# A change to a kernel

A Trainium2 kernel in raw Bass. Each change is traced through the code before it is run; then its result is given, and at the end why.

## The inputs

The reference program's inputs, by name, type and shape:

~~~text
x: float32 [8, 2048, 128]
adj: float32 [8, 2048, 2048]
nodemask: int32 [8, 2048]
L0_gnn_kernel: float32 [128, 128]
L1_gnn_Wr1: float32 [128, 128]
L1_gnn_Wx1: float32 [128, 128]
L1_gnn_b1: float32 [128]
L1_gnn_g1: float32 [128]
L1_gnn_be1: float32 [128]
L1_gnn_Wr2: float32 [128, 128]
L1_gnn_Wx2: float32 [128, 128]
L1_gnn_b2: float32 [128]
L1_gnn_g2: float32 [128]
L1_gnn_be2: float32 [128]
L1_gnn_Wr3: float32 [128, 128]
L1_gnn_Wx3: float32 [128, 128]
L1_gnn_b3: float32 [128]
L1_gnn_g3: float32 [128]
L1_gnn_be3: float32 [128]
L1_gnn_Wl: float32 [384, 128]
L1_gnn_bl: float32 [128]
~~~

## The kernel

This version passes the check below. Parts that the changes do not touch are left out, as marked.

~~~python
import concourse.bass as bass
from concourse import mybir
from contextlib import ExitStack
ALU = mybir.AluOpType
ACT = mybir.ActivationFunctionType
AX = mybir.AxisListType
F32 = mybir.dt.float32
F16 = mybir.dt.float16
U8 = mybir.dt.uint8
I8 = mybir.dt.int8
I32 = mybir.dt.int32
P = 128
ROUND2 = 1.5 * 2.0 ** 24
CODE = 8192.0
def row(buf, gp, q, lo, hi):
    return buf[:, bass.ds(gp * 2 + q, 1), lo:hi].rearrange("p a c -> p (a c)")
def rows4(t):
    return t[:].rearrange("p (a c) -> p a c", a=4)
def over_columns(t, n, width=P):
    return t.rearrange("p (g o) -> p g o", o=1).broadcast_to([P, n, width])
def over_blocks(t, n):
    return t.rearrange("p (o c) -> p o c", o=1).broadcast_to([P, n, t.shape[1]])
def dilate(nc, adj, adj_t, mask, x, x_diag, params, keep, removed_cols, u_dram, maskv):
    G, N, _ = adj.shape
    NB = N // P
    NQ = N // 512
    HB = NB // 2
    RING = 3
    TRING = 3
    assert G == N // P // 2
    AWAY = 3
    LAG = 2
    with ExitStack() as ctx:
        def sb(name, shape, dt):
            return ctx.enter_context(nc.sbuf_tensor(name, shape, dt))
        def ps(name, shape, dt):
            return ctx.enter_context(nc.psum_tensor(name, shape, dt))
        def sem(name):
            return ctx.enter_context(nc.semaphore(name))
# ... lines 40 to 122 left out
        def dist_count(t):
            return 2 * min(t, (NB - 1) * G) + max(0, t - (NB - 1) * G)
        def half_sums(u):
            return [("sum", u // 2, (u % 2) * HB + j) for j in range(HB)]
        reads = {(-1, 0): [("sign", 0, g) for g in range(G)]}
        for b in range(NB):
# ... lines 129 to 136 left out
        def sign_count(b, g):
            return first_read[b - 1, 0] + g + 1
        def agg_t(h):
            return tile_ring[:, (h + 1) * NB % TRING, :]
        def copies(b):
            cut = b + 1
            return [(i, lo, hi, kept) for i in range(2)
                    for lo, hi, kept in ((i * HB, min(cut, (i + 1) * HB), True), (max(cut, i * HB), (i + 1) * HB, False))
                    if lo < hi]
        def copied(t, half=0):
            b, g = divmod(t, G)
            return (G * sum(len(copies(i)) for i in range(b)) + (g * len(copies(b)) if g else 0)
                    + (sum(c[0] < half for c in copies(b)) if half else 0))
        def join_count(t):
            return max(0, min(t, 2 * G) - G) + 2 * max(0, t - 2 * G)
        def stores(b):
            return sum((i >= 1) + (i + 2 < NB) for i in range(b)) * G
        block = ctx.enter_context(nc.Block())
        def wait(eng, s, value):
            if value > 0:
                eng.wait_ge(s, value)
        @block.sync
        def _(sp):
            sp.dma_start(maski[:], mask).then_inc(mask_in, 16)
            def load_reads(key, some=slice(None)):
                for i, (kind, m, n) in list(enumerate(reads[key]))[some]:
                    t = first_read[key] + i
                    rows, g = (m, n) if kind == "sign" else (n, m)
                    wait(sp, adj_read, t - RING + 1)
                    sp.dma_start(adj_ring[:, t % RING, :], adj[g, rows * P:(rows + 1) * P, :]).then_inc(adj_in[t % RING], 16)
            load_reads((-1, 0))
            sp.dma_start(w0[:], params[:, 0, :]).then_inc(params_in, 16)
            sp.dma_start(diag[:], x_diag).then_inc(params_in, 16)
            for b in range(NB):
                if 1 <= b < NB - 1:
                    sp.wait_ge(cols_stored, 16 * stores(b))
                    wait(sp, joined, join_count(b * G))
                    sp.dma_start(removed_in[(b + 1) % 2][:, :, 0:b * P],
                                 removed_cols[:, (b + 1) * P:(b + 2) * P, 0:b * P].rearrange("g p c -> p g c")
                                 ).then_inc(removed_loaded, 16)
                load_reads((b, 0))
                if b % 2 == 0:
                    wait(sp, u_ready, b // 2)
                    sp.dma_start(xin[:], x[b // 2]).then_inc(x_in, 16)
                for j in range(HB):
                    t = b * HB + j
                    rows = (b % 2) * HB + j
                    wait(sp, tile_used, t - TRING + 1)
                    if rows == 0:
                        wait(sp, w0_done, b // 2 * NQ)
                    sp.dma_start(tile_ring[:, t % TRING, :], adj_t[b // 2, rows * P:(rows + 1) * P, :]).then_inc(tile_in[t % TRING], 16)
                    load_reads((b, 1), slice(j, j + 1))
        @block.gpsimd
        def _(pool):
            nc.gpsimd.memset(ident[:], 0.0).then_inc(consts, 1)
            nc.gpsimd.memset(above[:], 1.0).then_inc(consts, 1)
            nc.gpsimd.memset(ones[:], 1.0).then_inc(consts, 1)
            nc.gpsimd.memset(onesf[:], 1.0).then_inc(consts, 1)
            pool.wait_ge(consts, 4)
            nc.gpsimd.affine_select(out=ident[:], in_=ident[:], compare_op=ALU.not_equal, fill=1.0, base=0,
                                    pattern=[[-1, P]], channel_multiplier=1).then_inc(consts, 1)
            nc.gpsimd.affine_select(out=above[:], in_=above[:], compare_op=ALU.is_gt, fill=0.0, base=0,
                                    pattern=[[1, P]], channel_multiplier=-1).then_inc(consts, 1)
            def store_own(b):
                lo = b * P
                pool.wait_ge(own_kept, b + 1)
                pool.dma_start(keep[:, lo:lo + P, lo:lo + P].rearrange("g p c -> p g c"), keep_own[:]).then_inc(own_stored, 16)
            for b in range(NB):
# ... lines 205 to 207 left out
                for g in range(G):
                    t = b * G + g
                    pool.wait_ge(aways, t + 1)
                    nc.gpsimd.tensor_copy(own_gone[:, g, :], away[:, t % AWAY, lo:lo + P]).then_inc(own_saved, 1)
                    if b >= 1:
                        r = t - G
                        pool.wait_ge(joined, join_count(t + 1))
                        wait(pool, rows_stored[r % 2], 16 * (r // 2))
                        nc.gpsimd.tensor_scalar(keep_row[:, r % 2, 0:lo], away[:, t % AWAY, 0:lo], -1.0, 1.0,
                                                ALU.mult, ALU.add).then_inc(rows_ready, 1)
                        pool.wait_ge(rows_ready, r + 1)
                        pool.dma_start(keep[g, lo:lo + P, 0:lo], keep_row[:, r % 2, 0:lo]).then_inc(rows_stored[r % 2], 16)
                    if g == 0 and b % 2 == 0:
# ... lines 221 to 223 left out
                        wait(pool, u_stored, 16 * h)
                        nc.gpsimd.tensor_tensor(ybuf[:], xin[:], over_columns(dinv[:, h, :], NB), ALU.mult).then_inc(y_ready, 1)
                    t = b * HB + g
                    rows = (b % 2) * HB + g
                    pool.wait_ge(tile_in[t % TRING], 16 * (t // TRING + 1))
                    own_cols = tile_ring[:, t % TRING, rows * P:(rows + 1) * P]
                    nc.gpsimd.affine_select(out=own_cols, in_=own_cols, compare_op=ALU.not_equal, fill=1.0, base=0,
                                            pattern=[[-1, P]], channel_multiplier=1).then_inc(tile_ready, 1)
                h = b // 2
                if b % 2 == 1:
                    pool.wait_ge(relu_ready, (h + 1) * NB)
                    nc.gpsimd.tensor_tensor(ybuf[:], ybuf[:], xin[:], ALU.add).then_inc(u_ready, 1)
                    pool.wait_ge(u_ready, h + 1)
                    pool.dma_start(u_dram[h], ybuf[:]).then_inc(u_stored, 16)
# ... lines 238 to 243 left out
        def _(act):
# ... lines 245 to 260 left out
            for b in range(NB):
# ... lines 262 to 267 left out
                W = (b + 1) * P
# ... lines 269 to 312 left out
            def turn_own(b):
                pe.wait_ge(own_ready, b + 1)
                for g in range(G):
                    mm = pe.transpose(turned_own[:, g, :], own[b % 2][:, g, :], ident[:])
                mm.then_inc(own_turned, 1)
# ... lines 318 to 368 left out
        def _(dve):
            steps = [0]
            def then(ins):
                steps[0] += 1
                ins.then_inc(step, 1)
                dve.wait_ge(step, steps[0])
            def begin(ins):
                steps[0] += 1
                ins.then_inc(step, 1)
# ... lines 378 to 387 left out
            def bc(t):
                return over_columns(t[:], G)
            def scan(g, cols, m, start):
                width = cols.stop - cols.start
                v.tensor_tensor_scan(rank[:, g, cols], ones[:].broadcast_to([P, width]), m[:, g, cols], start,
                                     ALU.mult, ALU.add).then_inc(step, 1)
                steps[0] += 1
            def own_cols(b):
                dve.wait_ge(adj_read, sign_count(b, G - 1))
                v.tensor_copy(own[b % 2][:], member[b % 2][:, :, b * P:(b + 1) * P]).then_inc(own_ready, 1)
            def take_out(b, g):
                if b >= 2:
                    before = slice(0, (b - 1) * P)
                    m = member[b % 2]
                    dve.wait_ge(removed_loaded, 16 * (b - 1))
                    v.tensor_tensor(m[:, g, before], m[:, g, before], removed_in[b % 2][:, g, before], ALU.is_gt).then_inc(lower, 1)
            def first_ranks(b, g):
                wait(dve, aways, (b - 1) * G + g + 1)
                scan(g, slice(b * P, N), member[b % 2], 0.0)
                if b >= 2:
                    dve.wait_ge(lower, (b - 2) * G + g + 1)
                    scan(g, slice(0, (b - 1) * P), member[b % 2], 0.0)
            def keep_own_cols(b):
                dve.wait_ge(cols_ready, copied((b + 1) * G))
                dve.wait_ge(own_saved, (b + 1) * G)
                wait(dve, own_stored, 16 * b)
                v.scalar_tensor_tensor(keep_own[:], own_gone[:], 0.0, cols_out[:, b, :, :], ALU.is_equal,
                                       ALU.mult).then_inc(own_kept, 1)
# ... lines 416 to 418 left out
            for b in range(NB):
# ... lines 420 to 447 left out
                with dve.While(lambda: dve.snap(still) != 0):
                    done = dve.snap(rounds)
                    K = 13
                    k = [0]
                    def start(ins):
                        k[0] += 1
                        ins.then_inc(in_round, 1)
                    def link(ins):
                        start(ins)
                        dve.wait_ge(in_round, done * K + k[0])
# ... lines 458 to 529 left out
def passes(nc, adj_t, params, keep_dram, u_dram, maskv, x1_dram, r_dram, out):
    G, N, _ = adj_t.shape
    NB = N // P
    NQ = N // 512
    RING = 7
    KRING = 6
    PASSES = 3
    DELAY = 4
    DVE_DEG = (1, 4, 7, 10, 13)
    LAST = PASSES * G
    with ExitStack() as ctx:
        def sb(name, shape, dt=F32):
            return ctx.enter_context(nc.sbuf_tensor(name, shape, dt))
        def sem(name):
            return ctx.enter_context(nc.semaphore(name))
        ring = sb("ring", [P, RING, N])
        keep = sb("keep", [P, KRING, N], U8)
        y = sb("y", [P, G, NB, P])
        hbuf = [sb(f"hbuf{i}", [P, NB, P]) for i in range(2)]
        h_t = [sb(f"h_t{i}", [P, NB, P]) for i in range(2)]
        agg_t = sb("agg_t2", [P, N])
        obuf = sb("obuf", [P, NB, P])
        x1_buf = sb("x1_buf", [P, NB, P])
        deg_pool = [y[:, i].rearrange("p a c -> p (a c)") for i in (0, 1)]
        deg_dve = [y[:, i].rearrange("p a c -> p (a c)") for i in (2, 3)]
        w = sb("w", [P, 19, P])
        ident = sb("identf", [P, P])
        ones = sb("ones_f", [P, P])
        sums = sb("sums", [P, 2, 512])
        gain = sb("gain", [P, P])
        shift = sb("shift", [P, P])
        mean = sb("mean", [P, P])
        var = sb("var", [P, P])
        gain_col = sb("gain_col", [P, 1])
        shift_col = sb("shift_col", [P, 1])
        deg_inv = sb("deg_inv", [P, G, NB])
        mask2 = sb("mask2", [P, NB, G])
        ln_neg_mean = sb("ln_neg_mean", [P, NB])
        share = (obuf, x1_buf)
        centred_sq = [ring[:, i, :] for i in range(2)]
        ln_var = sb("ln_var", [P, NB])
        ln_scale = sb("ln_scale", [P, NB])
        ln_bias = sb("ln_bias", [P, NB])
        squares = sb("squares", [P, NB])
        norm = sb("norm", [P, NB])
        acc = [ctx.enter_context(nc.psum_tensor(f"acc2{i}", [P, 512], F32)) for i in range(NQ)]
        pe_a = [ctx.enter_context(nc.psum_tensor(f"pe_a{i}", [P, 512], F32)) for i in range(2)]
        pe_x = [ctx.enter_context(nc.psum_tensor(f"pe_x{i}", [P, 512], F32)) for i in range(2)]
        bias_row = [w[:, i, :] for i in (2, 5, 8)]
        gains = [w[:, i, :] for i in (9, 15, 17)]
        shifts = [w[:, i, :] for i in (10, 16, 18)]
        bl = w[:, 11, :]
        consts = sem("c_consts")
        params_in = sem("c_params_in")
        h_in = [sem(f"h_in{i}") for i in range(2)]
        tile_in = [sem(f"c_tile_in{i}") for i in range(RING)]
        keep_in = [sem(f"keep_in{i}") for i in range(KRING // 2)]
        masked = sem("masked")
        deg_added_pool = sem("deg_added_pool")
        deg_added_dve = sem("deg_added_dve")
        deg_done = sem("deg_done")
        deg_read = sem("deg_read")
        step = sem("c_step")
        pool_step = sem("c_pool_step")
        act_step = sem("c_act_step")
        summed = sem("summed")
        bn_var = sem("bn_var")
        bn_root = sem("bn_root")
        bn_ready = sem("bn_ready")
        bn_turned = sem("bn_turned")
        bn_cols = sem("bn_cols")
        ln_mean_ready = sem("ln_mean_ready")
        ln_squared = sem("ln_squared")
        ln_var_ready = sem("ln_var_ready")
        ln_root = sem("ln_root")
        ln_scale_ready = sem("ln_scale_ready")
        ln_done = sem("ln_done")
        share_taken = sem("share_taken")
        share_added = sem("share_added")
        centred = sem("centred")
        squares_ready = sem("squares_ready")
        squares_added = sem("squares_added")
        x1_stored = [sem(f"x1_stored{i}") for i in range(2)]
        x1_in = sem("x1_in")
        x1_added = sem("x1_added")
        h_ready = sem("h_ready")
        h_turned = sem("h_turned")
        h_t_ready = sem("h_t_ready")
        y_done = sem("y_done")
        y_read = sem("y_read")
        tile_used = sem("c_tile_used")
        agg_ready = sem("c_agg_ready")
        out_done = sem("out_done")
        out_read = sem("out_read")
        out_ready = sem("out_ready")
        norm_root = sem("norm_root")
        norm_ready = sem("norm_ready")
        r_ready = sem("r_ready")
        r_squared = sem("r_squared")
        r_summed = sem("r_summed")
        r_stored = sem("r_stored")
        out_scaled = sem("out_scaled")
        out_stored = sem("out_stored")
        block = ctx.enter_context(nc.Block())
        def wait(eng, s, value):
            if value > 0:
                eng.wait_ge(s, value)
        def deg_count(t, by_dve):
            return sum((i % NB in DVE_DEG) == by_dve for i in range(min(t, G * NB)))
        def tile(t):
            return ring[:, t % RING, :]
        def r_squares(n):
            return x1_buf[:].rearrange("p a c -> p (a c)") if n < 2 * G else agg_t[:]
        @block.sync
        def _(sp):
            sp.dma_start(w[:], params[:, 1:20, :]).then_inc(params_in, 16)
            for n in range(LAST):
                g = n % G
                for j in range(NB):
                    t = n * NB + j
                    rows = slice(j * P, (j + 1) * P)
                    wait(sp, tile_used, t - RING + 1)
                    wait(sp, deg_added_pool, deg_count(t - RING + 1, False))
                    wait(sp, deg_added_dve, deg_count(t - RING + 1, True))
                    sp.dma_start(tile(t), adj_t[g, rows, :]).then_inc(tile_in[t % RING], 16)
                    if j % 2 == 0:
                        wait(sp, masked, t - KRING + 2)
                        sp.dma_start(keep[:, t % KRING:t % KRING + 2, :],
                                     keep_dram[g, j * P:(j + 2) * P, :].rearrange("(a p) c -> p a c", p=P)
                                     ).then_inc(keep_in[t // 2 % (KRING // 2)], 16)
                    if j == 5 and n >= 2 * G:
                        wait(sp, x1_added, g)
                        if g == 0:
                            sp.wait_ge(r_summed, 2 * 2 * G * NQ)
                            for i in range(2):
                                sp.wait_ge(x1_stored[i], 16 * G // 2)
                        sp.dma_start(x1_buf[:], x1_dram[g]).then_inc(x1_in, 16)
        @block.gpsimd
        def _(pool):
            nc.gpsimd.memset(ident[:], 0.0).then_inc(consts, 1)
            nc.gpsimd.memset(ones[:], 1.0).then_inc(consts, 1)
            pool.wait_ge(consts, 2)
            nc.gpsimd.affine_select(out=ident[:], in_=ident[:], compare_op=ALU.not_equal, fill=1.0, base=0,
                                    pattern=[[-1, P]], channel_multiplier=1).then_inc(consts, 1)
            steps = [0]
            def then(ins):
                steps[0] += 1
                ins.then_inc(pool_step, 1)
                pool.wait_ge(pool_step, steps[0])
            def add_sums(n, q):
                if q == 0:
                    pool.wait_ge(r_ready, (n + 1) * NB)
                    pool.wait_ge(r_squared, n + 1)
                cols = slice(512 * q, 512 * q + 512)
                r = obuf[:, 4 * q:4 * q + 4, :].rearrange("p a c -> p (a c)")
                nc.gpsimd.tensor_tensor(sums[:, 0, :], sums[:, 0, :], r, ALU.add).then_inc(r_summed, 1)
                nc.gpsimd.tensor_tensor(sums[:, 1, :], sums[:, 1, :], r_squares(n)[:, cols], ALU.add).then_inc(r_summed, 1)
                pool.wait_ge(r_summed, 2 * (n * NQ + q + 1))
            for n in range(LAST):
                p, g = divmod(n, G)
                if g == 0:
                    wait(pool, summed, p)
                    then(nc.gpsimd.memset(sums[:], 0.0))
                for j in range(NB):
                    t = n * NB + j
                    if p == 0 and j not in DVE_DEG:
                        pool.wait_ge(masked, t + 1)
                        if j == 0:
                            wait(pool, deg_done, n - 1)
                            nc.gpsimd.tensor_copy(deg_pool[n % 2], tile(t)).then_inc(deg_added_pool, 1)
                        else:
                            pool.wait_ge(deg_added_pool, deg_count(t, False))
                            nc.gpsimd.tensor_tensor(deg_pool[n % 2], deg_pool[n % 2], tile(t), ALU.add).then_inc(deg_added_pool, 1)
                    if g > 0 and 10 <= j < 10 + NQ:
                        add_sums(n - 1, j - 10)
                if g == G - 1:
                    for q in range(NQ):
                        add_sums(n, q)
            for g in range(G):
                pool.wait_ge(ln_scale_ready, G + g + 1)
                nc.gpsimd.tensor_tensor(y[:, g], y[:, g], over_columns(ln_scale[:], NB), ALU.mult).then_inc(out_scaled, 1)
                pool.wait_ge(out_scaled, g + 1)
                pool.dma_start(out[g], y[:, g]).then_inc(out_stored, 16)
            pool.wait_ge(out_stored, 16 * G)
        @block.scalar
        def _(act):
            steps = [0]
            def load_h(n):
                wait(act, tile_used, min(n - 1, LAST) * NB)
                wait(act, h_turned, (n - 1) * NQ)
                if n >= 2:
                    act.wait_ge(x1_stored[n % 2], 16 * min(n // 2, G // 2))
                if n >= G:
                    act.wait_ge(r_stored, 16 * (n - G + 1))
                src = u_dram if n < G else r_dram
                act.dma_start(hbuf[n % 2][:], src[n % G]).then_inc(h_in[n % 2], 16)
            def turn(n):
                for q in range(NQ):
                    act.wait_ge(h_turned, n * NQ + q + 1)
                    if q == 0 and n >= 2:
                        act.wait_ge(out_done, min(n - 1, LAST) * NQ)
                        wait(act, y_done, (n - 1 - G) * NQ)
                    src = rows4(pe_a[q % 2])
                    dst = h_t[n % 2][:, 4 * q:4 * q + 4, :]
                    if n < LAST:
                        nc.scalar.activation(dst, src, ACT.Copy).then_inc(h_t_ready, 1)
                    else:
                        nc.scalar.activation(dst, src, ACT.Identity, scale=gain_col[:], bias=shift_col[:]).then_inc(h_t_ready, 1)
            def ln_squares(n):
                act.wait_ge(ln_mean_ready, n + 1)
                wait(act, r_summed, 2 * (n - 2) * NQ)
                for i in range(NB):
                    nc.scalar.activation(x1_buf[:, i, :], hbuf[n % 2][:, i, :], ACT.Square, bias=ln_neg_mean[:, i:i + 1],
                                         accum_out=ln_var[:, i:i + 1]).then_inc(ln_squared, 1)
                act.wait_ge(ln_var_ready, n + 1)
                nc.scalar.activation(ln_scale[:], ln_var[:], ACT.Sqrt).then_inc(ln_root, 1)
            def ln_apply(n):
                act.wait_ge(ln_scale_ready, n + 1)
                for i in range(NB):
                    nc.scalar.activation(hbuf[n % 2][:, i, :], hbuf[n % 2][:, i, :], ACT.Identity, scale=ln_scale[:, i:i + 1],
                                         bias=ln_bias[:, i:i + 1]).then_inc(ln_done, 1)
                store_x1(n)
            def store_x1(n):
                act.wait_ge(ln_done, (n + 1) * NB)
                act.dma_start(x1_dram[n], hbuf[n % 2][:]).then_inc(x1_stored[n % 2], 16)
            def norm_squares(n):
                act.wait_ge(out_ready, n + 1)
                act.wait_ge(out_done, (n + 1) * NQ)
                for i in range(NB):
                    nc.scalar.activation(agg_t[:, i * P:(i + 1) * P], obuf[:, i, :], ACT.Square,
                                         accum_out=squares[:, i:i + 1]).then_inc(act_step, 1)
                steps[0] += NB
                act.wait_ge(act_step, steps[0])
                nc.scalar.activation(norm[:], squares[:], ACT.Sqrt).then_inc(norm_root, 1)
            def norm_apply(n):
                act.wait_ge(norm_ready, n + 1)
                for i in range(NB):
                    nc.scalar.activation(obuf[:, i, :], obuf[:, i, :], ACT.Relu, scale=norm[:, i:i + 1]).then_inc(r_ready, 1)
                act.wait_ge(r_ready, (n + 1) * NB)
                act.dma_start(r_dram[n % G], obuf[:]).then_inc(r_stored, 16)
                nc.scalar.activation(r_squares(n), obuf[:].rearrange("p a c -> p (a c)"), ACT.Square).then_inc(r_squared, 1)
            def bn(p):
                act.wait_ge(bn_var, p)
                nc.scalar.activation(var[:], var[:], ACT.Sqrt).then_inc(bn_root, 1)
            load_h(0)
            load_h(1)
            ln_squares(0)
            ln_apply(0)
            turn(0)
            for n in range(LAST):
                p, g = divmod(n, G)
                if g == 0 and p > 0:
                    bn(p)
                    turn(n)
                if p == 0 and g + 1 < G:
                    ln_squares(n + 1)
                if g > 0:
                    norm_squares(n - 1)
                if g > 0:
                    norm_apply(n - 1)
                if p == 0 and g + 1 < G:
                    ln_apply(n + 1)
                act.wait_ge(tile_used, (n + 1) * NB)
                if n > 2 * G:
                    act.wait_ge(r_summed, 2 * n * NQ)
                for q in range(NQ):
                    nc.scalar.activation(agg_t[:, 512 * q:512 * q + 512], acc[q][:], ACT.Copy).then_inc(agg_ready, 1)
                load_h(n + 2)
                if g + 1 < G:
                    turn(n + 1)
                if g == G - 1:
                    norm_squares(n)
                    norm_apply(n)
            bn(PASSES)
            act.wait_ge(bn_cols, 1)
            def take_share(g):
                if g == 0:
                    act.wait_ge(x1_added, G)
                    act.wait_ge(r_stored, 16 * LAST)
                    act.wait_ge(r_summed, 2 * LAST * NQ)
                if g >= 2:
                    act.wait_ge(share_added, g - 1)
                for i in range(NB):
                    q, a = divmod(i, 4)
                    if a == 0:
                        act.wait_ge(y_done, (2 * G + g) * NQ + q + 1)
                    nc.scalar.activation(share[g % 2][:, i, :], pe_x[q % 2][:, a * P:(a + 1) * P], ACT.Copy,
                                         scale=mask2[:, i, g:g + 1]).then_inc(share_taken, 1)
            def root(g):
                act.wait_ge(ln_var_ready, G + g + 1)
                nc.scalar.activation(ln_scale[:], ln_var[:], ACT.Sqrt).then_inc(ln_root, 1)
            turn(LAST)
            take_share(0)
            load_h(LAST + 2)
            turn(LAST + 1)
            for g in range(G):
                if g + 1 < G:
                    take_share(g + 1)
                if g + 3 < G:
                    load_h(LAST + g + 3)
                if g + 2 < G:
                    turn(LAST + g + 2)
                act.wait_ge(centred, g + 1)
                wait(act, squares_added, g - 1)
                nc.scalar.activation(centred_sq[g % 2], y[:, g].rearrange("p a c -> p (a c)"), ACT.Square).then_inc(squares_ready, 1)
                if g > 0:
                    root(g - 1)
            root(G - 1)
            for i in range(2):
                act.wait_ge(x1_stored[i], 16 * G // 2)
        @block.tensor
        def _(pe):
            pe.wait_ge(consts, 3)
            pe.wait_ge(params_in, 16)
            def batch_sums(p):
                pe.wait_ge(r_summed, 2 * p * G * NQ)
                pe.wait_ge(out_read, p * G * NQ)
                for i in range(2):
                    for a in range(4):
                        mm = pe.matmul(pe_x[0][:, i * P:(i + 1) * P], ones[:], sums[:, i, a * P:(a + 1) * P],
                                       start=(a == 0), stop=(a == 3))
                mm.then_inc(summed, 1)
            def turn_h(n):
                if n < G:
                    pe.wait_ge(ln_done, (n + 1) * NB)
                elif n < LAST:
                    pe.wait_ge(h_ready, n - G + 1)
                else:
                    pe.wait_ge(h_in[n % 2], 16 * (n // 2 + 1))
                for q in range(NQ):
                    wait(pe, h_t_ready, n * NQ + q - 1)
                    wait(pe, out_read, min(n if n % G == 0 else n - 1, LAST) * NQ)
                    for a in range(4):
                        mm = pe.transpose(pe_a[q % 2][:, a * P:(a + 1) * P], hbuf[n % 2][:, 4 * q + a, :], ident[:])
                    mm.then_inc(h_turned, 1)
            def wl_share(n):
                wl = w[:, 12 + n // G - 1, :]
                m = n - G
                for q in range(NQ):
                    pe.wait_ge(h_t_ready, n * NQ + q + 1)
                    wait(pe, y_read, min(m * NQ + q - 1, 2 * G * NQ))
                    if n >= LAST:
                        wait(pe, share_taken, 4 * ((n - LAST) * NQ + q - 1))
                    for a in range(4):
                        mm = pe.matmul(pe_x[q % 2][:, a * P:(a + 1) * P], h_t[n % 2][:, 4 * q + a, :], wl, start=True, stop=True)
                    mm.then_inc(y_done, 1)
            def degrees(n):
                pe.wait_ge(deg_added_pool, deg_count((n + 1) * NB, False))
                pe.wait_ge(deg_added_dve, deg_count((n + 1) * NB, True))
                wait(pe, out_read, n * NQ)
                pe.wait_ge(h_t_ready, min(n + 2, G) * NQ)
                for i in range(NB):
                    cols = slice(i * P, (i + 1) * P)
                    pe.matmul(pe_x[0][:, i:i + 1], deg_pool[n % 2][:, cols], ones[:, 0:1], start=True, stop=False)
                    mm = pe.matmul(pe_x[0][:, i:i + 1], deg_dve[n % 2][:, cols], ones[:, 0:1], start=False, stop=True)
                mm.then_inc(deg_done, 1)
                pe.wait_ge(deg_read, n + 1)
            def output(n, ahead):
                p = n // G
                wr, wx = w[:, 3 * p, :], w[:, 3 * p + 1, :]
                if p == 0:
                    degrees(n)
                pe.wait_ge(h_t_ready, ahead * NQ)
                wait(pe, y_read, (ahead - G) * NQ)
                for q in range(NQ):
                    pe.wait_ge(agg_ready, n * NQ + q + 1)
                    wait(pe, out_read, n * NQ + q - 1)
                    for a in range(4):
                        i = 4 * q + a
                        cols = slice(a * P, (a + 1) * P)
                        pe.matmul(pe_a[q % 2][:, cols], agg_t[:, i * P:(i + 1) * P], wr, start=True, stop=True)
                        mm = pe.matmul(pe_x[q % 2][:, cols], h_t[n % 2][:, i, :], wx, start=True, stop=True)
                    mm.then_inc(out_done, 1)
            turn_h(0)
            for n in range(LAST):
                p, g = divmod(n, G)
                if g == 0 and p > 0:
                    batch_sums(p)
                    turn_h(n)
                    wl_share(n)
                wait(pe, agg_ready, n * NQ)
                for j in range(NB):
                    t = n * NB + j
                    if j == DELAY and g > 0 and p == 0:
                        output(n - 1, n + 1)
                    pe.wait_ge(masked, t + 1)
                    for q in range(NQ):
                        mm = pe.matmul(acc[q][:], hbuf[n % 2][:, j, :], ring[:, t % RING, 512 * q:512 * q + 512],
                                       start=(j == 0), stop=(j == NB - 1))
                    mm.then_inc(tile_used, 1)
                if g + 1 < G:
                    turn_h(n + 1)
                    if p > 0:
                        wl_share(n + 1)
                if g == G - 1:
                    output(n, n + 1)
                elif p > 0:
                    output(n, n + 2)
            batch_sums(PASSES)
            pe.wait_ge(bn_ready, PASSES)
            pe.transpose(pe_x[1][:, 0:P], gain[:], ident[:])
            pe.transpose(pe_x[1][:, P:2 * P], shift[:], ident[:]).then_inc(bn_turned, 1)
            pe.wait_ge(bn_cols, 1)
            turn_h(LAST)
            for g in range(G):
                wl_share(LAST + g)
                if g + 1 < G:
                    turn_h(LAST + g + 1)
        @block.vector
        def _(dve):
            v = nc.vector
            steps = [0]
            def then(ins):
                steps[0] += 1
                ins.then_inc(step, 1)
                dve.wait_ge(step, steps[0])
            done = [0]
# ... lines 947 to 960 left out
            def ln_mean(k):
                if k < G:
                    dve.wait_ge(h_in[k % 2], 16 * (k // 2 + 1))
                    src = hbuf[k % 2][:]
                else:
                    src = y[:, k - G]
                wait(dve, ln_done, min(k, G) * NB)
                then(v.tensor_reduce(ln_neg_mean[:], src, AX.X, ALU.add))
                v.tensor_scalar(ln_neg_mean[:], ln_neg_mean[:], -1.0 / P, None, ALU.mult).then_inc(ln_mean_ready, 1)
            def ln_variance(k):
                if k < G:
                    dve.wait_ge(ln_squared, (k + 1) * NB)
                v.tensor_scalar(ln_var[:], ln_var[:], 1.0 / P, 1e-5, ALU.mult, ALU.add).then_inc(ln_var_ready, 1)
            def ln_scales(k):
                dve.wait_ge(ln_root, k + 1)
                if k >= G:
                    v.reciprocal(ln_scale[:], ln_scale[:]).then_inc(ln_scale_ready, 1)
                    return
                then(v.reciprocal(ln_scale[:], ln_scale[:]))
                v.tensor_tensor(ln_bias[:], ln_neg_mean[:], ln_scale[:], ALU.mult).then_inc(ln_scale_ready, 1)
            def batch_norm(p):
                M = 1.0 / (G * N)
                dve.wait_ge(summed, p)
                then(v.tensor_scalar(mean[:], pe_x[0][:, 0:P], M, None, ALU.mult))
                then(v.tensor_tensor(gain[:], mean[:], mean[:], ALU.mult))
                then(v.scalar_tensor_tensor(var[:], pe_x[0][:, P:2 * P], M, gain[:], ALU.mult, ALU.subtract))
                then(v.tensor_scalar(var[:], var[:], 0.0, None, ALU.max))
                v.tensor_scalar(var[:], var[:], 1e-5, None, ALU.add).then_inc(bn_var, 1)
                dve.wait_ge(bn_root, p)
                then(v.reciprocal(gain[:], var[:]))
                then(v.tensor_tensor(gain[:], gain[:], gains[p - 1], ALU.mult))
                then(v.tensor_tensor(shift[:], mean[:], gain[:], ALU.mult))
                v.tensor_tensor(shift[:], shifts[p - 1], shift[:], ALU.subtract).then_inc(bn_ready, 1)
                dve.wait_ge(bn_ready, p)
            def normalize(n):
                dve.wait_ge(h_in[n % 2], 16 * (n // 2 + 1))
                h = hbuf[n % 2]
                then(v.tensor_tensor(h[:], h[:], over_blocks(gain[:], NB), ALU.mult))
                v.tensor_tensor(h[:], h[:], over_blocks(shift[:], NB), ALU.add).then_inc(h_ready, 1)
            def add_y(n):
                p, g = divmod(n, G)
                m = n - G
                for q in range(NQ):
                    dve.wait_ge(y_done, m * NQ + q + 1)
                    yq = y[:, g, 4 * q:4 * q + 4, :]
                    if p == 1:
                        v.tensor_copy(yq, rows4(pe_x[q % 2])).then_inc(y_read, 1)
                    else:
                        v.tensor_tensor(yq, yq, rows4(pe_x[q % 2]), ALU.add).then_inc(y_read, 1)
            def add_x1(n):
                g = n % G
                yg = y[:, g]
                dve.wait_ge(y_read, (n - G + 1) * NQ)
                then(v.tensor_tensor(yg, yg, over_columns(maskv[:, :, g], NB), ALU.mult))
                then(v.tensor_tensor(yg, yg, over_blocks(bl, NB), ALU.add))
                then(v.tensor_tensor(yg, yg, over_columns(maskv[:, :, g], NB), ALU.mult))
                dve.wait_ge(x1_in, 16 * (g + 1))
                v.tensor_tensor(yg, yg, x1_buf[:], ALU.add).then_inc(x1_added, 1)
            def read_out(n):
                g = n % G
                wait(dve, r_stored, 16 * n)
                wait(dve, r_summed, 2 * n * NQ)
                wait(dve, r_squared, n)
                for q in range(NQ):
                    dve.wait_ge(out_done, n * NQ + q + 1)
                    o = obuf[:, 4 * q:4 * q + 4, :]
                    then(v.tensor_tensor(o, rows4(pe_a[q % 2]), over_columns(deg_inv[:, g, 4 * q:4 * q + 4], 4), ALU.mult))
                    v.tensor_tensor(o, o, rows4(pe_x[q % 2]), ALU.add).then_inc(out_read, 1)
                dve.wait_ge(out_read, (n + 1) * NQ)
                v.tensor_tensor(obuf[:], obuf[:], over_blocks(bias_row[n // G], NB), ALU.add).then_inc(out_ready, 1)
            def norm_scale(n):
                dve.wait_ge(norm_root, n + 1)
                then(v.tensor_scalar(norm[:], norm[:], 1e-12, None, ALU.max))
                then(v.reciprocal(norm[:], norm[:]))
                v.tensor_tensor(norm[:], norm[:], maskv[:, :, n % G], ALU.mult).then_inc(norm_ready, 1)
            def degree(n):
                dve.wait_ge(deg_done, n + 1)
                v.tensor_scalar(deg_inv[:, n, :], pe_x[0][:, 0:NB], 1.0, None, ALU.max).then_inc(deg_read, 1)
                dve.wait_ge(deg_read, n + 1)
                then(v.reciprocal(deg_inv[:, n, :], deg_inv[:, n, :]))
            dve.wait_ge(params_in, 16)
            then(v.tensor_tensor(mask2[:], maskv[:], maskv[:], ALU.mult))
            ln_mean(0)
            mask_until(1)
            ln_variance(0)
            mask_until(2)
            ln_scales(0)
            for n in range(LAST):
                p, g = divmod(n, G)
                first = n * NB
                if g == 0 and p > 0:
                    batch_norm(p)
                    normalize(n)
                    add_y(n)
                if p == 0:
                    if g + 1 < G:
                        ln_mean(n + 1)
                    mask_until(first + DELAY + 2)
                    if g > 0:
                        degree(n - 1)
                        read_out(n - 1)
                    if g + 1 < G:
                        ln_variance(n + 1)
                        mask_until(first + 8)
                        ln_scales(n + 1)
                    mask_until(first + 9)
                    if g > 0:
                        norm_scale(n - 1)
                else:
                    mask_until(first + 5)
                    if g > 0:
                        norm_scale(n - 1)
                    mask_until(first + 7)
                    if g + 1 < G:
                        normalize(n + 1)
                mask_until(first + 12)
                if p == PASSES - 1:
                    add_x1(n)
                mask_until(first + NB + 2)
                if g + 1 < G and p > 0:
                    add_y(n + 1)
                if g == G - 1 or p > 0:
                    if p == 0:
                        degree(n)
                    read_out(n)
                if g == G - 1:
                    norm_scale(n)
            batch_norm(PASSES)
            dve.wait_ge(bn_turned, 1)
            then(v.tensor_copy(gain_col[:], pe_x[1][:, 0:1]))
            v.tensor_copy(shift_col[:], pe_x[1][:, P:P + 1]).then_inc(bn_cols, 1)
            for g in range(G + 1):
                if g < G:
                    yg = y[:, g]
                    dve.wait_ge(share_taken, NB * (g + 1))
                    v.tensor_tensor(yg, yg, share[g % 2][:], ALU.add).then_inc(share_added, 1)
                    dve.wait_ge(share_added, g + 1)
                if g >= 2:
                    ln_scales(G + g - 2)
                if g < G:
                    ln_mean(G + g)
                    dve.wait_ge(ln_mean_ready, G + g + 1)
                    v.tensor_tensor(yg, yg, over_columns(ln_neg_mean[:], NB), ALU.add).then_inc(centred, 1)
                if g >= 1:
                    dve.wait_ge(squares_ready, g)
                    wait(dve, ln_scale_ready, G + g - 1)
                    v.tensor_reduce(ln_var[:], centred_sq[(g - 1) % 2].rearrange("p (a c) -> p a c", c=P), AX.X,
                                    ALU.add).then_inc(squares_added, 1)
                    dve.wait_ge(squares_added, g)
                    wait(dve, out_scaled, g - 1)
                    ln_variance(G + g - 1)
            ln_scales(2 * G - 1)
def program(nc, adj, adj_t, mask, x, x_diag, params, out):
    G, N, _ = adj.shape
    NB = N // P
    def scratch(name, shape, dt):
        return nc.dram_tensor(name, shape, dt).ap()
    keep_dram = scratch("keep_dram", (G, N, N), U8)
    removed_cols = scratch("removed_cols", (G, N, N), U8)
    u_dram = scratch("u_dram", (G, P, NB, P), F32)
    x1_dram = scratch("x1_dram", (G, P, NB, P), F32)
    r_dram = scratch("r_dram", (G, P, NB, P), F32)
    with ExitStack() as ctx:
        maskv = ctx.enter_context(nc.sbuf_tensor("maskv", [P, NB, G], F32))
        dilate(nc, adj, adj_t, mask, x, x_diag, params, keep_dram, removed_cols, u_dram, maskv)
        passes(nc, adj_t, params, keep_dram, u_dram, maskv, x1_dram, r_dram, out)
def kernel(**inputs):
    import numpy as _np
    import concourse.bacc as _bacc
    from concourse import mybir as _mybir
    from concourse.bass_utils import run_bass_kernel_spmd as _run
    adj, x, mask = (_np.asarray(inputs[n]) for n in ("adj", "x", "nodemask"))
    G, N, D = x.shape
    NB = N // P
    def weight(name):
        return _np.asarray(inputs[name]).reshape(-1, P, D)
    def spread(name):
        return _np.broadcast_to(_np.asarray(inputs["L1_gnn_" + name]), (1, P, D))
    params = _np.concatenate(
        [weight("L0_gnn_kernel"), weight("L1_gnn_Wr1"), weight("L1_gnn_Wx1"), spread("b1"),
         weight("L1_gnn_Wr2"), weight("L1_gnn_Wx2"), spread("b2"), weight("L1_gnn_Wr3"), weight("L1_gnn_Wx3"),
         spread("b3"), spread("g1"), spread("be1"), spread("bl"), weight("L1_gnn_Wl"),
         spread("g2"), spread("be2"), spread("g3"), spread("be3")]).transpose(1, 0, 2)
    laid_out = {
        "adj": adj,
        "adj_t": adj.transpose(0, 2, 1),
        "mask": mask.reshape(G, NB, P).transpose(2, 1, 0),
        "x": x.reshape(G, NB, P, D).transpose(0, 2, 1, 3),
        "x_diag": _np.diagonal(adj, axis1=1, axis2=2).reshape(G, NB, P).transpose(2, 0, 1),
        "params": params,
    }
    nc = _bacc.Bacc("TRN2", target_bir_lowering=False, num_devices=1)
    arrays, args = {}, []
    for name, a in laid_out.items():
        a = _np.ascontiguousarray(a)
        arrays[f"in_{name}_dram"] = a
        args.append(nc.dram_tensor(f"in_{name}_dram", a.shape, _mybir.dt.from_np(a.dtype), kind="ExternalInput").ap())
    args.append(nc.dram_tensor("out_dram", (G, P, NB, D), F32, kind="ExternalOutput").ap())
    program(nc, *args)
    r = _run(nc, [arrays], core_ids=[0])
    return r.results[0]["out_dram"].transpose(0, 2, 1, 3).reshape(G, N, D)
~~~

## The check

Each version is built for the chip and then run in the instruction-level simulator with its race detector on. The run must end, and the outputs must be finite and agree with the reference within bounds. A version can fail by a data race, a semaphore race, a deadlock, NaN or inf, wrong values, a read of memory that it has not written, or a refusal by the build. The simulator fills memory that was never written with NaN and refuses most reads of bytes that still belong to an earlier tile.

## Change 1, to the kernel above

~~~diff
--- before.py
+++ after.py
@@ -627,6 +627,7 @@
         r_ready = sem("r_ready")
         r_squared = sem("r_squared")
         r_summed = sem("r_summed")
+        squares_summed = sem("squares_summed")
         r_stored = sem("r_stored")
         out_scaled = sem("out_scaled")
         out_stored = sem("out_stored")
@@ -679,9 +680,14 @@
             def add_sums(n, q):
                 if q == 0:
                     pool.wait_ge(r_ready, (n + 1) * NB)
-                    pool.wait_ge(r_squared, n + 1)
+                    if n % G < G - 1:
+                        pool.wait_ge(r_squared, n + 1)
                 cols = slice(512 * q, 512 * q + 512)
                 r = obuf[:, 4 * q:4 * q + 4, :].rearrange("p a c -> p (a c)")
+                if n % G == G - 1:
+                    nc.gpsimd.tensor_tensor(sums[:, 0, :], sums[:, 0, :], r, ALU.add).then_inc(r_summed, 2)
+                    pool.wait_ge(r_summed, 2 * (n * NQ + q + 1))
+                    return
                 nc.gpsimd.tensor_tensor(sums[:, 0, :], sums[:, 0, :], r, ALU.add).then_inc(r_summed, 1)
                 nc.gpsimd.tensor_tensor(sums[:, 1, :], sums[:, 1, :], r_squares(n)[:, cols], ALU.add).then_inc(r_summed, 1)
                 pool.wait_ge(r_summed, 2 * (n * NQ + q + 1))
@@ -843,6 +849,7 @@
             pe.wait_ge(params_in, 16)
             def batch_sums(p):
                 pe.wait_ge(r_summed, 2 * p * G * NQ)
+                pe.wait_ge(squares_summed, p * NQ)
                 pe.wait_ge(out_read, p * G * NQ)
                 for i in range(2):
                     for a in range(4):
@@ -1085,6 +1092,11 @@
                     read_out(n)
                 if g == G - 1:
                     norm_scale(n)
+                    dve.wait_ge(r_squared, n + 1)
+                    for q in range(NQ):
+                        v.tensor_tensor(sums[:, 1, :], sums[:, 1, :], r_squares(n)[:, 512 * q:512 * q + 512],
+                                        ALU.add).then_inc(squares_summed, 1)
+                        dve.wait_ge(squares_summed, p * NQ + q + 1)
             batch_norm(PASSES)
             dve.wait_ge(bn_turned, 1)
             then(v.tensor_copy(gain_col[:], pe_x[1][:, 0:1]))
~~~

### Trace

Step 1. The hunks in order.
- Hunk 1: a new semaphore `squares_summed`.
- Hunk 2 (Pool, `add_sums`): for `n % G == G - 1` the wait on `r_squared` goes, the add into `sums[:, 1, :]` goes, and the add into `sums[:, 0, :]` increments `r_summed` by 2.
- Hunk 3 (PE, `batch_sums`): an extra wait, `squares_summed >= p * NQ`.
- Hunk 4 (DVE): after `norm_scale(n)` at `g == G - 1`, a wait on `r_squared`, then NQ adds from `r_squares(n)` into `sums[:, 1, :]`, each incrementing `squares_summed` and waited for.
- Buffers touched: `sums`, `obuf` (read), `x1_buf` (n < 2G) or `agg_t` (n >= 2G) through `r_squares`. No PSUM bank changes.

Step 2. Counts of `r_summed`. The constants use G = NB/2 and NQ = NB/4; with NB = 16 these are G = 8, NQ = 4, LAST = 24. Before, each (n, q) added 1 + 1. Now n = 0..6 add 1 + 1 and n = 7 adds 2. After n = 7, q = 0 the value is 2*(28+1) = 58, the value waited for; after q = 3 it is 64. At n = 15 it ends at 128, at n = 23 at 192. Every old threshold is still reached. Is an increment of 2 legal on a compute instruction? The Trainium skill's overview says compute semaphores increment by 1, stated beside the 16 of DMA; it does not say whether a larger value is refused by a builder. This stays a small open risk.

Step 3. Counts of `squares_summed`. p = 0: DVE waits 1, 2, 3, 4; p = 1: 5 to 8; p = 2: 9 to 12. `batch_sums(1)` waits 4, `batch_sums(2)` waits 8, `batch_sums(3)` waits 12. Only DVE increments it and nothing clears it, so no wait can be met by a different increment.

Step 4. Is `sums[:, 1, :]` shared safely between Pool and DVE? At n = 7 DVE must follow Pool's adds for n = 6. `read_out(7)` runs earlier on DVE and holds `wait(dve, r_summed, 2 * n * NQ)`, that is 56, which is met only when all adds of n = 0..6 are complete. Pool's memset for the pass also precedes those. On the far side, the next memset follows `wait(pool, summed, p)`; `summed` comes from `batch_sums(p)`, which now waits for `squares_summed`. PE therefore reads after DVE's last add, and Pool clears after PE. Both sides are closed.

Step 5. Operands. `tensor_tensor` on DVE has two SBUF fp32 inputs of [128, 512], both starting at partition 0, and output in SBUF. The quadrant rule for two SBUF inputs is kept. In-place exact overlap of `sums[:, 1, :]` was already the form on Pool, and `tensor_tensor` has no 2-port mode, so no half-split ordering arises. Consecutive adds touch different columns of the squares but the same output, and each is waited for by `dve.wait_ge(squares_summed, p * NQ + q + 1)`.

Step 6. Deadlock? At n = 7 DVE waits for `r_squared >= 8`, raised by `norm_apply(7)` on ACT. That needs `norm_ready >= 8`, given by `norm_scale(7)` just before the new lines on DVE. ACT's path there (`norm_squares(7)`, `norm_apply(7)`) needs `out_ready` from `read_out(7)`, also earlier on DVE. PE reaches `batch_sums(1)` without being needed by either. No cycle appears in the printed lines; `mask_until` is left out, but it is not called between `norm_scale(n)` and the adds.

Step 7. What else did the removed Pool wait and read carry? Before, `r_summed` reaching 2*(n+1)*NQ meant that `r_squares(n)` had been written by ACT and fully read by Pool. For n % G == 7 it now means only that `obuf` was read. Every later writer of `obuf`, `x1_buf` and `agg_t` that relies on `r_summed` has to be checked.

Step 8. `obuf`. `read_out(n + 1)` waits for `r_summed` and separately `wait(dve, r_squared, n)`, so ACT's Square read of `obuf` is still covered. In the tail, `take_share` writes `obuf` from the same ACT queue and after `bn(PASSES)`, whose `bn_var` follows `batch_sums(3)`, and so DVE's adds, which wait for `r_squared >= 24`. Covered.

Step 9. `x1_buf` after n = 7. The next writer is `norm_apply(8)`, ACT's Square into `r_squares(8)`. It follows `norm_squares(8)`, which waits for `out_ready >= 9`, raised by `read_out(8)` on DVE. DVE issues that after it has waited for `squares_summed >= 4`. So the read of n = 7 is complete first.

Step 10. `agg_t` after n = 23. No further copy into `agg_t` follows the loop, and `r_squares(23)` is its last write; DVE reads it after `r_squared >= 24`. Nothing overwrites it.

Step 11. `x1_buf` after n = 15, where `r_squares(15)` is still `x1_buf` because 15 < 16. The next writer is a DMA on the sync queue at n = 16, j = 5:
`sp.wait_ge(r_summed, 2 * 2 * G * NQ)` = 128, then `x1_stored[i]` >= 64 each, then `sp.dma_start(x1_buf[:], x1_dram[g])`. `wait(sp, x1_added, 0)` is skipped. `x1_stored` was completed in pass 0.
Under the old code 128 included Pool's reads of the squares of n = 15. Under the new code the last increments come from `sums[:, 0, :]` adds, which need only `r_ready >= 256`.
On ACT, `norm_apply(15)` raises `r_ready`, waits for it, starts the store, and only then writes `x1_buf` by Square. Nothing makes Pool's four adds follow that Square, and nothing makes them follow DVE's four reads.

Step 12. Do sync's other waits supply the order? With t = 261 at n = 16, j = 5: `tile_used >= 255`, met by matmuls of pass 1, before PE's `batch_sums(2)`. At j = 4, `masked >= 260 - 6 + 2 = 256`; `mask_until(first + NB + 2)` at n = 15 asks for 258 before `read_out(15)`, so this is met before the new adds. The `keep_in` and `tile_in` increments are sync's own. The degree waits concern pass 0 only. None passes through `r_squared >= 16` or `squares_summed >= 8`.
So the DMA's write of `x1_buf` is unordered with ACT's Square write and with DVE's reads of the same bytes.

Step 13. Does timing hide it? After `r_ready` Pool has four two-input adds of 512 elements, about 1.1 µs each by the Trainium skill's 2.6 cycles per element on GPSIMD, and ACT has a Square of 2048 elements, about 1.9 µs, followed by four DVE adds. The two chains are of similar length, and the DMA has a latency of its own, so values may survive; the missing order remains on every schedule for a detector that follows semaphores.

Step 14. Weighing. The `sums` hand-over, counts and other buffers close. The `x1_buf` reload at the start of pass 2 lost its guard, because `r_summed` no longer stands for the squares of n = 15. The increment of 2 is a minor build risk. The forecast is a data race on `x1_buf` between the sync DMA and the DVE read, with ACT's Square exposed as well.

Verdict before the run: it fails with a data race (chance of passing: 5 in 100).

### Result

The version failed with a data race.

~~~text
RaceCondition: Single-core race (core 0)
WRITE(x1_buf) without proper synchronization with prior op READ(x1_buf) which is DVE instruction #2795, but this WRITE is only synchronized with DVE instructions through #2794. The current op is SDMA packets on HWDGE queue of SP (qSPDynamicHW) engines 0,1,2,3,4,5,6,7,8,9,10,11,12,13,14,15 (#803 on engine 0).
Prior Instruction I-23701 : DVE TensorTensor wait:S[r_squared]>=16 out=[dt.float32@sums_set+512:[[1024, 128], [1, 512]]] in=[dt.float32@sums_set+512:[[1024, 128], [1, 512]], dt.float32@x1_buf_set:[[2048, 128], [1, 512]]] op=AluOpType.add  update:S[squares_summed]++1
Current Instruction I-14127 :  SP DMACopy wait:S[x1_stored1]>=64 out=[dt.float32@x1_buf_set:[[2048, 128], [1, 2048]]] in=[dt.float32@x1_dram_set:[[2048, 128], [1, 2048]]] queue=qSPDynamicHW mode=Copy oob_is_err=True cce_op=AluOpType.bypass single_packet=False ant_dge_precooked=True  update:S[x1_in]+=16
~~~

## Trying a fix

Step 11 found it: the `x1_buf` reload waits for `r_summed` at 128, then `x1_stored1` at 64, while the prior DVE read increments `squares_summed`. With G = 8 and NQ = 4, two passes of squares end at 2 * NQ = 8, the wait the sync queue needs.

~~~diff
--- before.py
+++ after.py
@@ -663,4 +663,5 @@
                         if g == 0:
                             sp.wait_ge(r_summed, 2 * 2 * G * NQ)
+                            sp.wait_ge(squares_summed, 2 * NQ)
                             for i in range(2):
                                 sp.wait_ge(x1_stored[i], 16 * G // 2)
~~~

Count 8 comes after all four DVE reads of n = 15, and they follow ACT's Square through `r_squared >= 16`, so both accesses precede the reload. Increments 9 to 12 follow the counted ones on DVE. Tiles through t = 261 are issued before the wait, while DVE needs masking only to 258, so no cycle appears. Left-out lines and an `r_summed` increment of 2 keep a small risk. Chance of passing: 93 in 100.

The patched version passed the check.

The run confirms that the one added wait is enough and that the sync queue still gets past it; the patched version was not run on a chip. The patch cures the fault and adds no more order than the reload needs: the whole change stays. It gives up only the chance for the sync queue to issue this reload, and the loads behind it, before DVE's adds of n = 15.

## Why change 1 failed

The rule comes from the code and the message: a DMA that reloads a buffer must be ordered after whatever last reads it, here by a wait. Before the change Pool read the squares of n = 15 in `add_sums`, and both adds raised `r_summed`, so `sp.wait_ge(r_summed, 2 * 2 * G * NQ)` covered those reads.

On a chip the engines are independent and an unsynchronized access is a real hazard (the Trainium skill, architecture page), so the sums could take in `x1` data; not run.

The trace in hindsight. The forecast was right, by the real cause. Steps 11 and 12 decided it, and both hold.

The result settles step 2's doubt about the build: the increment of 2 was accepted, and the patched version keeps it; the chip's view of it is not run. Step 12's second pair, ACT's Square against the DMA, is not named by the message; in the patched version the new wait orders it, because DVE's adds follow `r_squared >= 16`. Step 13's timing stays an estimate. Step 6 leaned lightly on the unseen `mask_until`; the patched version shows no deadlock there.

To carry over. When a read of a reused buffer moves to another engine and a new semaphore, search every wait on the old semaphore, on every queue, and ask which later writer of that buffer relied on it to cover the moved read.
